# A change to a kernel

A Trainium2 kernel in raw Bass. Each change is traced through the code before it is run; then its result is given, and at the end why.

## The inputs

The reference program's inputs, by name, type and shape:

~~~text
x: float32 [2, 256, 256]
ctx_768: float32 [2, 4096, 192]
mask_BxS_bf1: bool [2, 256]
mask_BxS2_bf1: bool [2, 4096]
L0_xattn_Wq: float32 [256, 256]
L0_xattn_bq: float32 [256]
L0_xattn_Wk: float32 [192, 256]
L0_xattn_bk: float32 [256]
L0_xattn_Wv: float32 [192, 256]
L0_xattn_bv: float32 [256]
L0_xattn_Wo: float32 [256, 256]
L0_xattn_bo: float32 [256]
L0_attn_Uq: float32 [8, 32, 32]
L0_attn_Vq: float32 [8, 32, 32]
L0_attn_bq: float32 [8, 32]
L0_attn_Uk: float32 [8, 32, 32]
L0_attn_Vk: float32 [8, 32, 32]
L0_attn_bk: float32 [8, 32]
L0_attn_Uv: float32 [8, 32, 32]
L0_attn_Vv: float32 [8, 32, 32]
L0_attn_bv: float32 [8, 32]
L0_ffn_gate_w: float32 [16, 256]
L0_ffn_w1: float32 [16, 256, 128]
L0_ffn_w3: float32 [16, 256, 128]
L0_ffn_w2: float32 [16, 128, 256]
L1_xattn_Wq: float32 [256, 128]
L1_xattn_Wk: float32 [192, 128]
L1_xattn_Wv: float32 [192, 256]
L1_xattn_W_film_in: float32 [256, 512]
L1_xattn_b_film_in: float32 [512]
L1_xattn_W_film_out: float32 [256, 512]
L1_xattn_b_film_out: float32 [512]
L1_xattn_g_norm_in: float32 [256]
L1_xattn_b_norm_in: float32 [256]
L1_xattn_g_norm_out: float32 [256]
L1_xattn_b_norm_out: float32 [256]
L1_xattn_g_ffn: float32 [256]
L1_xattn_b_ffn: float32 [256]
L1_xattn_W1: float32 [256, 1024]
L1_xattn_b1: float32 [1024]
L1_xattn_W2: float32 [1024, 256]
L1_xattn_b2: float32 [256]
L1_xattn_log_dt: float32 [256]
L1_xattn_A_re: float32 [256, 64]
L1_xattn_A_im: float32 [256, 64]
L1_xattn_C_re: float32 [256, 64]
L1_xattn_C_im: float32 [256, 64]
L1_xattn_D_skip: float32 [256]
L1_xattn_mod_gate: float32 []
L1_attn_W_Q: float32 [8, 256, 32]
L1_attn_W_K: float32 [8, 256, 32]
L1_attn_W_V: float32 [8, 256, 32]
L1_attn_W_G: float32 [256, 256]
L1_attn_W_O: float32 [256, 256]
L1_attn_gn_weight: float32 [256]
L1_attn_gn_bias: float32 [256]
L1_ffn_W: float32 [32, 256, 256]
L1_ffn_b: float32 [32, 256]
L1_ffn_ids: int32 [8]
L1_ffn_weights: float32 [8]
~~~

## The kernel

This version passes the check below. Parts that the changes do not touch are left out, as marked.

~~~python
import math
import numpy as np
import concourse.bass as bass
from concourse import mybir
F32 = mybir.dt.float32
BF16 = mybir.dt.bfloat16
F32R = mybir.dt.float32r
I32 = mybir.dt.int32
U8 = mybir.dt.uint8
BYTES = {F32: 4, F32R: 4, BF16: 2, I32: 4, U8: 1}
ALU = mybir.AluOpType
ACT = mybir.ActivationFunctionType
AX = mybir.AxisListType
P = 128
D = 256
# ... lines 16 to 18 left out
S = 256
# ... lines 20 to 37 left out
    def up(self, ins, by=1):
        self.n += by
        return ins.then_inc(self.sem, by)
    def at(self, n):
        return self.sem, self.base + n
# ... lines 43 to 45 left out
    def do(self, ins, flag=None):
        flag = flag or self.own
# ... lines 48 to 52 left out
    def then(self, ins, flag=None):
# ... lines 54 to 73 left out
def build(nc, ins, out):
    pe, act, dve, pool, sp = nc.tensor, nc.scalar, nc.vector, nc.gpsimd, nc.sync
# ... lines 76 to 78 left out
    def sb(name, shape, dt=F32):
        size = -(-math.prod(shape[1:]) * BYTES[dt] // 32) * 32
        spot[0] += size
        assert spot[0] <= END, (name, spot[0] - END)
        return nc.alloc_sbuf_tensor_at(name, shape, dt, offset=spot[0] - size)
    def phase_begins(at=None):
# ... lines 85 to 95 left out
    def flag(name):
        f = Flag(*idle.pop(0)) if idle else Flag(nc.alloc_semaphore(name), 0)
        flags[-1].append(f)
        return f
# ... lines 100 to 108 left out
    bank = nc.alloc_psum_tensor("bank", [P, 8, 512], F32)
# ... lines 110 to 133 left out
        ident_made.up(pool.affine_select(out=ident[:, :], in_=ident[:, :], compare_op=ALU.not_equal, fill=1.0,
                                         base=0, pattern=[[-1, P]], channel_multiplier=1))
# ... lines 136 to 161 left out
    def turn_scalar(k, banks=(0, 1)):
        for kt in range(2):
            act.wait_ge(*turned.at(2 * k + kt + 1))
            xT_made.up(act.copy(xT[:, kt, :], bank[:, banks[kt], :]))
# ... lines 166 to 179 left out
    NSTATE, LA, LB = 64, 32, 8
    W2S = 2 * NSTATE
# ... lines 182 to 185 left out
    Bp = [sb(f"Bp{c}", [P, 4, LB, 32]) for c in "ri"]
    spot[0] = END - 2 * S2 * 4
    Ap = [sb(f"Ap{c}", [P, 4, LA, 32]) for c in "ri"]
# ... lines 189 to 192 left out
    are, aim, cre, cim = (sb(n, [P, 2, NSTATE]) for n in ("are", "aim", "cre", "cim"))
    wch = [sb(f"wch{c}", [P, 2, NSTATE]) for c in "ri"]
# ... lines 195 to 230 left out
    def s4_tensor():
        pe.wait_ge(*wch_made.at(4))
        for k, src in enumerate(s4_src):
# ... lines 234 to 239 left out
    def s4_scalar():
        for k, dst in enumerate(s4_dst):
# ... lines 242 to 244 left out
            s4T_made.up(act.copy(dst[:, :], bank[:, 7, k % 4 * P:(k % 4 + 1) * P]))
# ... lines 246 to 250 left out
    spot[0] = LATER + 2 * 4 * LB * 32 * 4
# ... lines 252 to 284 left out
    q_stack_d = nc.dram_tensor("q_stack_d", [NH, NROW, S], F32).ap()
    k_parts_d = nc.dram_tensor("k_parts_d", [NB * D, 2, S2], F32).ap()
    k1_parts_d = nc.dram_tensor("k1_parts_d", [NB * P, 2, S2], F32).ap()
# ... lines 288 to 291 left out
    ctx_turned, c_high, c_low, k_made, v_made, kh_done, kl_done, v_copied, v1_made = (flag(n) for n in (
        "ctx_turned", "c_high", "c_low", "k_made", "v_made", "kh_done", "kl_done", "v_copied", "v1_made"))
# ... lines 294 to 297 left out
    def load_key_parts(queue, p, a, q):
        cols = slice(q * 1024, (q + 1) * 1024)
# ... lines 300 to 315 left out
    def keys_sync():
# ... lines 317 to 321 left out
        for name, at, n in WEIGHTS:
# ... lines 323 to 339 left out
        for n in range(NBLK):
# ... lines 341 to 343 left out
            cols = slice(blk * BLK, (blk + 1) * BLK)
# ... lines 345 to 375 left out
    def keys_scalar():
# ... lines 377 to 381 left out
        def split_turned(n):
# ... lines 383 to 386 left out
            c_high.up(act.copy(ch[j][:, :], bank[:, 0, :]))
            c_high.up(act.copy(c2[j][0:DCM, :], bank[0:DCM, 1, :]))
        def copy_values(n, h):
# ... lines 390 to 393 left out
            v_copied.up(act.copy(V[:, c0:c0 + 2, :, 0:D0], bank[:, 5, :].rearrange("p (c h d) -> p c h d", c=2, h=H0)))
        def key_high(n, m):
# ... lines 396 to 400 left out
            else:
                kh_done.up(act.copy(kparts[n % 2][:, m, 0, :], bank[:, 2 + m, :]))
        act.wait_ge(*w_in_f.at(16 * 9))
        w_high.up(act.copy(w1h[:, :], wraw1[:, :]))
        w_high.up(act.copy(w2h[:, :], wraw2[:, :]))
        split_turned(0)
        act.wait_ge(*bias_in.at(32))
        for n in range(NBLK):
# ... lines 409 to 412 left out
            if n in (3, 4):
                act.wait_ge(*turned.at(n - 2))
                xT_made.up(act.copy(xT[:, n - 3, :], bank[:, 7, :]))
# ... lines 416 to 424 left out
    def keys_pool():
# ... lines 426 to 431 left out
        for j, q in enumerate(qs):
# ... lines 433 to 444 left out
    def keys_vector():
# ... lines 446 to 488 left out
        for n in range(NBLK):
            first_max(n, "A")
# ... lines 491 to 495 left out
            first_max(n, "B")
# ... lines 497 to 512 left out
    def keys_tensor():
# ... lines 514 to 554 left out
        def first_max(n, where):
# ... lines 556 to 567 left out
            for a in range(2):
                rows = slice(HALF_P * a, HALF_P * a + NROW)
# ... lines 570 to 574 left out
        for n in range(NBLK):
# ... lines 576 to 582 left out
            def keys(m, at):
                if n:
                    pe.wait_ge(*kl_done.at(3 * (n - 1) + m + 1))
                for k, (w, c) in enumerate(products):
                    t = pe.matmul(bank[:, 2 + m, :], w[:, at:at + P], c[:, :], start=(k == 0), stop=(k == 4))
                k_made.up(t)
            def values(h):
                if n or h:
                    pe.wait_ge(*v_copied.at(2 * n + h))
                for q in (2 * h, 2 * h + 1):
                    o = bank[:, 5, (q % 2) * D:(q % 2 + 1) * D]
                    for k, (w, c) in enumerate(products):
# ... lines 595 to 598 left out
            first_max(n, "A")
# ... lines 600 to 605 left out
            first_max(n, "B")
# ... lines 607 to 619 left out
        nmax_made.up(dve.tensor_reduce(nmax[:, :, :].rearrange("p t (a m) -> p a t m", a=2)[:, :, :, MAX_ROW],
                                       rmax[p % 2][:, :, :, :], AX.X, ALU.max, negate=True))
    phase_merges()
    NP_ = NH // 2
    G = 8
    UNITS = 32
    LEAD = 5
    TURN0, TURN1 = 1, 12
    PB = NP_ // 2
    spot[0] = kparts_at
    ks[0] = sb("ks0", [P, S2], F32R)
    s1, s2 = (sb(n, [P, 4, LA // 4, 32]) for n in ("s1", "s2"))
    assert spot[0] <= kparts_at + 2 * 3 * 2 * BLK * 4
    pT = sb("pT", [P, 8, 2 * S])
    sums = sb("sums", [P, NP_ - 1, P])
    wo, bob = sb("wo", [P, 2, D]), sb("bob", [P, 1, D])
    oT = sb("oT", [P, 2 * S])
    rden = sb("rden", [P, NP_, 4])
# ... lines 638 to 643 stand in the diff
    wo_in, aoc_made, x_biased = flag("wo_in"), flag("aoc_made"), flag("x_biased")
    def steps_of(m, u):
        return [(m, u)] + [(m - 1, "rows")] * (u == 1 and m > 1)
    def begun(p, j):
        return 16 * p + (min(1 + 2 * j, j + 1 + LEAD) if p == 0 else j + 1 + LEAD)
    def ahead(p, j):
        out = []
        for i in range(begun(p, j - 1) if p or j else 0, begun(p, j)):
            m, u = 1 + i // 16, i % 16
            out += steps_of(m, u) if m < NP_ else [(NP_ - 1, "rows")] * (m == NP_ and u == 1)
        return out
    def beside(p, j):
        out = ahead(p, j) + [(p - 1, "sums")] * (j == 4 and p == NP_ - 1)
        return out + [(j // TURN1, "turned")] * (p == NP_ - 1 and j in (TURN0, TURN1))
    passing = [(0, "rows")]
    for p in range(NP_):
        for j in range(16):
            passing += beside(p, j)
    passing += [(NP_ - 1, "sums")]
    place = {what: at for at, what in enumerate(passing)}
    def powers_pool():
# ... lines 665 to 703 left out
        keep(Ap[0][:, :, 0, :], AR)
        keep(Ap[1][:, :, 0, :], AI)
        keep(Bp[0][:, :, 1, :], a[0][:, :])
        keep(Bp[1][:, :, 1, :], a[1][:, :])
        gps.then(pool.memset(Bp[0][:, :, 0, :], 1.0))
        gps.then(pool.memset(Bp[1][:, :, 0, :], 0.0))
# ... lines 710 to 714 left out
        def extend(pw, m, cur):
            zb = [q[:, :].rearrange("p (q a g) -> p q a g", q=4, a=1).to_broadcast([P, 4, min(m, LA // 4), 32]) for q in zz[cur]]
            for lo in range(0, m, LA // 4):
                n = min(m, LA // 4)
                cmul(pw[0][:, :, m + lo:m + lo + n, :], pw[1][:, :, m + lo:m + lo + n, :],
                     pw[0][:, :, lo:lo + n, :], pw[1][:, :, lo:lo + n, :],
                     zb[0], zb[1], s1[:, :, 0:n, :], s2[:, :, 0:n, :])
        cur = 0
        for m in (2, 4):
            cur = square(cur)
            extend(Bp, m, cur)
        for m in (1, 2, 4, 8, 16):
            cur = square(cur)
            extend(Ap, m, cur)
        powers_made.up(pool.tensor_scalar(Bp[1][:, :, :, :], Bp[1][:, :, :, :], -1.0, 0.0, ALU.mult, ALU.add))
        pool.wait_ge(*powers_made.at(1))
# ... lines 731 to 737 left out
        at = place[p, "rows"]
# ... lines 739 to 749 left out
    def add_rows(p):
        at = place[p, "rows"]
        rows = slice(0, HALF_P + MAX_ROW + 1)
# ... lines 753 to 756 left out
        max_read.up(t)
    def heads_sync():
        def load_queries(p):
            if p >= 3:
                sp.wait_ge(*st_made.at(UNITS * (p - 2)))
            load_pair_queries(sp, p)
        def load_keys(p, q):
            if p >= 3:
                sp.wait_ge(*st_made.at(UNITS * (p - 2) + 8 * (q + 1)))
            for a in range(2):
                load_key_parts(sp, p, a, q)
        for q in range(2, 4):
            load_keys(1, q)
        for j in range(2):
            sp.wait_ge(*kparts_out[j].at(48 * (NBLK // 2)))
        load_key_ones(sp, 2)
        for q in range(4):
            load_keys(2, q)
# ... lines 775 to 784 stand in the diff
            if u == 0:
                pe.wait_ge(*query_in[p % 3].at(32 * (p // 3 + 1)))
                if p < 3:
                    pe.wait_ge(*kones_in[p % 2].at(32))
            if u % 4 == 0:
                pe.wait_ge(*key_in[p % 2][c // 2].at(96 * (p // 2 + 1)))
            if at >= 2:
                pe.wait_ge(*max_read.at(at - 1))
            for a in range(2):
                rows = slice(HALF_P * a, HALF_P * a + NROW)
                t = pe.matmul(bank[:, 2 * (at % 2) + a, :], qs[p % 3][rows, qt * P:(qt + 1) * P],
                              keys_of(p)[rows, c * 512:(c + 1) * 512], start=True, stop=True)
            max_made.up(t)
        def add_quarters(p):
            at = place[p, "sums"]
            pe.wait_ge(*oT_copied.at(p + 1))
            pe.wait_ge(*max_read.at(at - 1))
            max_made.up(fold_quarters(bank[:, 2 * (at % 2), 0:P]))
# ... lines 803 to 810 left out
        def turn_sums(b):
# ... lines 812 to 815 left out
            for i, p in enumerate(range(b * PB, min((b + 1) * PB, NP_ - 1))):
                t = pe.transpose(bank[:, 2 * (at % 2) + i // 4, i % 4 * P:(i % 4 + 1) * P], sums[:, p, :], ident[:, :])
            max_made.up(t)
        def scores(p, j):
# ... lines 820 to 826 left out
            for c in range(2):
                k0 = (2 * j + c) * P
                for a in range(2):
                    rows = slice(HALF_P * a, HALF_P * a + NROW)
# ... lines 831 to 901 left out
    def heads_scalar():
# ... lines 903 to 908 left out
        def sum_out(p):
# ... lines 910 to 912 left out
            oT_copied.up(act.copy(oT[:, :], bank[:, 7, :]))
# ... lines 914 to 921 left out
        xT_made.up(act.copy(xT[:, :, S:2 * S], bank[:, 1, :].rearrange("p (k n) -> p k n", k=2)))
    def heads_vector():
# ... lines 924 to 947 left out
        def divide_turned(b):
            at = place[b, "turned"]
            p0, p1 = b * PB, min((b + 1) * PB, NP_ - 1)
            if b == 0:
                dve.wait_ge(*powers_made.at(1))
# ... lines 953 to 968 left out
        for p, u in passing[1:]:
            if u == "rows":
                add_rows(p)
            elif u == "turned":
                divide_turned(p)
            elif u == "sums" and p < NP_ - 1:
                take_sums(p)
                if p == NP_ - 2:
                    add_batch(0)
            elif u == "sums":
                divide_last()
            else:
                max_step(p, u)
        add_batch(1)
    run(keys_sync, keys_vector, keys_scalar, keys_pool, keys_tensor)
    run(heads_sync, powers_pool, heads_vector, heads_scalar, heads_tensor)
    phase_ends()
# ... lines 986 to 991 stand in the diff
    film = sb("film", [P, 2, 2, 2 * D])
# ... lines 993 to 998 stand in the diff
    w13p = [sb(f"w13p{j}", [P, 2, 2, 2, FI], F32R) for j in range(WB)]
    w2p = [sb(f"w2p{j}", [P, 2, D], F32R) for j in range(WB)]
    gwr = sb("gwr", [NE, D])
    gwT = sb("gwT", [P, 2, NE])
    w_in = [flag(f"w_in{i}") for i in range(WB)]
    gate_in, wh_split, wl_split = flag("gate_in"), flag("wh_split"), flag("wl_split")
    mask_d = nc.dram_tensor("mask_d", [NB, S2], F32).ap()
    mask_in, mrow_made, mask_stored = flag("mask_in"), flag("mrow_made"), flag("mask_stored")
    wv_in, film_w_in, wv_turned, wvT_made, wvf_made, wvf_copied, wvf_stored = (flag(n) for n in (
        "wv_in", "film_w_in", "wv_turned", "wvT_made", "wvf_made", "wvf_copied", "wvf_stored"))
    def load_expert(e):
        for k, w in enumerate((ins["L0_ffn_w1"], ins["L0_ffn_w3"])):
            w_in[e % WB].up(sp.dma_start(w13[e % WB][:, k, :, :], w[e].rearrange("(k p) i -> p k i", p=P)), 16)
        w_in[e % WB].up(sp.dma_start(w2e[e % WB][:, :], ins["L0_ffn_w2"][e]), 16)
    def expert_high(e):
        j = e % WB
        act.wait_ge(*w_in[j].at(48 * (e // WB + 1)))
        wh_split.up(act.copy(w13p[j][:, 0, :, :, :], w13[j][:, :, :, :]))
        wh_split.up(act.copy(w2p[j][:, 0, :], w2e[j][:, :]))
# ... lines 1018 to 1023 left out
    FILM_ROWS = (slice(0, P), slice(P, DC))
# ... lines 1025 to 1051 left out
    mA_zero, pick_made, sA_scored, mA_made, mA_turned, mT_made, sT_made, pA_made, oA_made, oA_divided, oA_turned, xA_added = (
        flag(n) for n in ("mA_zero", "pick_made", "sA_scored", "mA_made", "mA_turned", "mT_made", "sT_made", "pA_made",
                          "oA_made", "oA_divided", "oA_turned", "xA_added"))
    def low_sync():
        for c in "qkv":
            low_in.up(sp.dma_start(Un[c][:, :, :], ins["L0_attn_U" + c].rearrange("(m h) d r -> (h d) m r", m=2)), 16)
            low_in.up(sp.dma_start(Vn[c][:, :, :], ins["L0_attn_V" + c].rearrange("(m h) r d -> (h r) m d", m=2)), 16)
        for k, c in enumerate("qk"):
            lowb_in.up(sp.dma_start(lowb[:, k, :], ins["L0_attn_b" + c].rearrange("(m h) d -> (h d) m", m=2)), 16)
        lowb_in.up(sp.dma_start(lowbv[:, 0, :], ins["L0_attn_bv"].rearrange("h d -> (h d)").rearrange("(a n) -> a n", a=1)
                                .to_broadcast([P, D])), 16)
        mask_in.up(sp.dma_start(m8[:, :], ins["mask_BxS2_bf1"].rearrange("b (c n) -> (b c) n", c=P // NB)), 16)
        wv_in.up(sp.dma_start(wv1[:, :], ins["L1_xattn_Wv"][0:P, :]), 16)
        wv_in.up(sp.dma_start(wv2[:, :], ins["L1_xattn_Wv"][P:DC, :]), 16)
        gate_in.up(sp.dma_start(gwr[:, :], ins["L0_ffn_gate_w"]), 16)
        for k, n in enumerate(("in", "out")):
            film_w_in.up(sp.dma_start(film[:, k, :, :], halves("L1_xattn_W_film_" + n)), 16)
        for e in range(WB):
# ... lines 1070 to 1075 stand in the diff
        pool.wait_ge(*mA_zero.at(1))
        mrow_made.up(pool.tensor_scalar(mrow[:, :], m8[:, :], 1e18, -1e18, ALU.mult, ALU.add))
        pool.wait_ge(*lowb_in.at(48))
        pool.wait_ge(*ln_made.at(4 * 2))
        x_biased.up(pool.tensor_tensor(x[:, :, :], x[:, :, :], lowbv[:, :, :].to_broadcast([P, NT, D]), ALU.add))
# ... lines 1081 to 1086 stand in the diff
        for k, c in enumerate("qkv"):
            pe.wait_ge(*U_turned.at(k + 1))
            for m in range(2):
                for h in range(4):
                    r = slice(h * DA, (h + 1) * DA)
                    t = pe.matmul(bank[r, 2, (2 * k + m) * DA:(2 * k + m + 1) * DA], Vn[c][r, m, :], UT[c][r, m, :],
                                  start=True, stop=True)
        lowW_made.up(t)
        pe.wait_ge(*lowW_copied.at(1))
        for m in range(2):
            pe.wait_ge(*xT_made.at(5 + m))
            for k in range(2):
                for h in range(4):
# ... lines 1100 to 1105 stand in the diff
                    r, at = slice(h * DA, (h + 1) * DA), (2 * i + m) * DA
                    t = pe.matmul(bank[:, h, at:at + DA], xT[r, m, i * P:(i + 1) * P], lowW[r, 2, m, :],
                                  start=True, stop=True)
            lowv_made.up(t)
        def scores(i):
            b0 = 0 if i else 4
            if i == 0:
                for m in range(2):
                    pe.wait_ge(*qk_made[m].at(2))
            elif i == 1:
                pe.wait_ge(*vA_made.at(1))
            else:
                pe.wait_ge(*mA_made.at(i))
            for m in range(2):
                for h in range(4):
                    r = slice(h * DA, (h + 1) * DA)
                    t = pe.matmul(bank[:, b0 + h, m * S:(m + 1) * S], qk["q"][r, m, i * P:(i + 1) * P],
                                  qk["k"][r, m, i // 2 * S:(i // 2 + 1) * S], start=True, stop=True)
# ... lines 1124 to 1129 left out
        def key_scores(u):
# ... lines 1131 to 1136 left out
            q = slice(b * S, (b + 1) * S)
            for kc in range(2):
                for h in (h0, h0 + 1):
                    r = slice(h * DA, (h + 1) * DA)
                    pe.matmul(bank[:, 4 + h, kc * S:(kc + 1) * S], qk["k"][r, m, b * S + kc * P:b * S + (kc + 1) * P],
                              qk["q"][r, m, q], start=True, stop=False)
                for h in (h0, h0 + 1):
                    r = slice(h * DA, (h + 1) * DA)
                    t = pe.matmul(bank[:, 4 + h, kc * S:(kc + 1) * S], pick[r, m, :], mT[r, q], start=False, stop=True)
            sT_made.up(t)
        def weigh(b, m):
# ... lines 1148 to 1153 left out
            for kc in range(2):
                for to, row in ((m, 0), (2 + m, 1)):
                    for h in range(4):
                        r = slice(h * DA, (h + 1) * DA)
# ... lines 1158 to 1177 left out
        scores(2)
        pe.wait_ge(*wvT_made.at(2))
        key_scores(0)
        key_scores(1)
        scores(3)
        key_scores(2)
        key_scores(3)
        turn_maxima(1, 3)
        weigh(0, 0)
        key_scores(4)
        weigh(0, 1)
        key_scores(5)
        key_scores(6)
        key_scores(7)
        turn_out(0)
        weigh(1, 0)
        weigh(1, 1)
        film_products(0, 6)
# ... lines 1196 to 1201 stand in the diff
        for k in range(2):
            act.wait_ge(*low_up.at(2 + k + 1))
            if k == 0:
                act.wait_ge(*lowb_in.at(48))
                act.wait_ge(*lowq_scaled.at(1))
                qk_made[1].up(act.activation(qk["q"][:, 1, :], bank[:, 6, :], ACT.Identity, bias=lowb[:, 0, 1:2],
                                          scale=float(DA) ** -0.5))
            else:
                qk_made[1].up(act.activation(qk["k"][:, 1, :], bank[:, 7, :], ACT.Identity, bias=lowb[:, 1, 1:2]))
        act.wait_ge(*lowv_made.at(NT))
        vA_made.up(act.copy(vA[:, :, :, :].rearrange("p i (m h) d -> p h (i m) d", m=2),
                            bank[:, 0:4, 0:S].rearrange("p h (n d) -> p h n d", d=DA)))
        act.wait_ge(*wv_turned.at(1))
        wvT_made.up(act.copy(wvT[:, :, :].rearrange("p k c -> p (k c)"), bank[:, 5, 0:2 * DC]))
        wvT_made.up(act.copy(gwT[:, :, :].rearrange("p a b -> p (a b)"), bank[:, 5, 2 * DC:2 * DC + 2 * NE]))
        def copy_maxima(b, at):
            act.wait_ge(*mA_turned.at(b + 1))
            mT_made.up(act.copy(mT[:, b * S:(b + 1) * S], bank[:, at, 0:S]))
# ... lines 1220 to 1236 left out
        for k in range(2):
            act.wait_ge(*wvf_made.at(k + 1))
            wvf_copied.up(act.copy(wvf1[:, k, :], bank[:, 6 + k, :]))
    def low_vector():
# ... lines 1241 to 1251 left out
        for k, c in enumerate("qk"):
# ... lines 1253 to 1287 left out
    weight = sb("weight", [P, NT, NE])
    nm, den = sb("nm", [P, NT]), sb("den", [P, NT])
    xTp = sb("xTp", [P, 2, 2, T], F32R)
    gate = [sb(f"gate{j}", [P, T]) for j in range(2)]
    hid = [sb(f"hid{j}", [P, T]) for j in range(2)]
    hidp = [sb(f"hidp{j}", [P, 2, T], F32R) for j in range(3)]
    PRODUCTS = ((0, 0), (1, 0), (0, 1))
    lg_made, nm_made, prob_made, gu_made, gate_done, hid_done, y_made, y_added = (flag(n) for n in (
        "lg_made", "nm_made", "prob_made", "gu_made", "gate_done", "hid_done", "y_made", "y_added"))
    xh_split, xl_split, hh_split, hl_split = (flag(n) for n in ("xh_split", "xl_split", "hh_split", "hl_split"))
    def moe_sync():
        for e in range(WB, NE):
            sp.wait_ge(*wl_split.at(2 * (e - WB + 1)))
            sp.wait_ge(*wh_split.at(2 * (e - WB + 1)))
            load_expert(e)
            if e == 6:
                sp.wait_ge(*wvf_copied.at(4))
                wvf_stored.up(sp.dma_start(wvf_d[0:P], wvf1[:, :, :]), 16)
# ... lines 1306 to 1311 stand in the diff
        turn_tensor(tokens_of(xn))
        film_products(1, 4, (1,))
        pe.wait_ge(*xT_made.at(8))
        for i in range(NT):
            for kt in range(2):
                t = pe.matmul(bank[:, 7, i * NE:(i + 1) * NE], xT[:, kt, i * P:(i + 1) * P], gwT[:, kt, :],
                              start=(kt == 0), stop=(kt == 1))
        lg_made.up(t)
        def up(e):
            b0 = 2 * (e % 3)
            pe.wait_ge(*wh_split.at(2 * e + 1))
            pe.wait_ge(*wl_split.at(2 * e + 1))
            if e >= 3:
                pe.wait_ge(*hid_done.at(e - 2))
            for k in range(2):
                for n, (wp, xp) in enumerate(PRODUCTS):
                    for kt in range(2):
                        t = pe.matmul(bank[:, b0 + k, :], w13p[e % WB][:, wp, k, kt, :], xTp[:, xp, kt, :],
                                      start=(n == 0 and kt == 0), stop=(n == 2 and kt == 1))
            gu_made.up(t)
        def down(e):
# ... lines 1333 to 1336 left out
            for i in range(NT):
                if i % 2 == 0 and e:
                    pe.wait_ge(*y_added.at(NT * (e - 1) + i + 2))
                for n, (hp, wp) in enumerate(PRODUCTS):
# ... lines 1341 to 1357 left out
    def moe_scalar():
        norm_scalar(2)
        def copy_film(k):
            act.wait_ge(*wvf_made.at(3 + k))
            wvf_copied.up(act.copy(wvf2[:, k, :], bank[0:DCM, 4 + k, :]))
        copy_film(0)
        for kt in range(2):
            act.wait_ge(*turned.at(2 * 3 + kt + 1))
            xT_made.up(act.copy(xT[:, kt, :], bank[:, kt, :]))
            xh_split.up(act.copy(xTp[:, 0, kt, :], bank[:, kt, :]))
# ... lines 1368 to 1376 left out
        def high(e):
# ... lines 1378 to 1380 left out
            hh_split.up(act.copy(hidp[e % 3][:, 0, :], hid[e % 2][:, :]))
# ... lines 1382 to 1431 left out
                    dve.wait_ge(*y_made.at(2 * e + i // 2 + 1))
                y_added.up(dve.scalar_tensor_tensor(x[:, i, :], bank[:, 6 + i // 2, (i % 2) * D:(i % 2 + 1) * D],
                                                    weight[:, i, e:e + 1], x[:, i, :], ALU.mult, ALU.add))
        for e in range(2):
            times_gate(e)
            low(e)
        for e in range(NE):
            if e + 2 < NE:
                times_gate(e + 2)
            add(e)
            if e + 2 < NE:
                low(e + 2)
        dve.wait_ge(*y_added.at(NT * NE))
    run(moe_sync, moe_vector, moe_pool, moe_scalar, moe_tensor)
    phase_ends()
    phase_ends()
    H1, D1, KTOP = 4, 32, 32
    MASK_ROW = 3 * D1
# ... lines 1450 to 1456 stand in the diff
    HID = 4 * D
    MT = HID // P
    NAMES = ("g_norm_out", "b_norm_out", "D_skip", "b2")
    K1s = [sb(f"K1s{h}", [P, S2], F32R) for h in range(H1)]
    ahead_top = spot[0]
    spot[0] = ahead_top - H1 * S2 * 4
    tabs = sb("tabs", [P, 4, 2, S])
    wvf1, wvf2 = sb("wvf1_", [P, 2, 2 * D]), sb("wvf2_", [DCM, 2, 2 * D])
    gb = sb("gb", [P, 2, 2 * D])
    vecs = sb("vecs", [P, len(NAMES), D])
    W1 = sb("W1", [P, 2, HID])
    xh = sb("xh", [P, NT, D])
    c0T = [sb("c0T1", [P, T]), sb("c0T2", [DCM, T])]
    W2 = sb("W2", [P, MT, D])
    xt = sb("xt", [P, NT, D])
    KT = sb("KT", [P, 2, D])
    mgate = sb("mgate", [P, 1])
# ... lines 1474 to 1479 left out
    work = [sb(f"work{i}", [P, S2]) for i in range(3)]
    prepared = spot[0]
    spot[0] = prepared - S2 * 4
    xt_, xh_, norm_in = sb("xt_", [P, NT, D]), sb("xh_", [P, NT, D]), sb("norm_in", [P, 2, D])
    assert spot[0] <= prepared
    spot[0] = LATER + 2 * 4 * LB * 32 * 4
    wq1, wq3 = sb("wq1", [P, 2, P]), sb("wq3", [P, 2 * H1, 3, D1])
    assert spot[0] <= END - 2 * S2 * 4
    spot[0] = prepared
    k1_in = [[flag(f"k1_in{h}{k}") for k in range(4)] for h in range(H1)]
    wq1_in, norm_in_in, wq3_made, qone_made, q1_made, q1_high, q1_low, xh_made1, x_kept = (flag(n) for n in (
        "wq1_in", "norm_in_in", "wq3_made", "qone_made", "q1_made", "q1_high", "q1_low", "xh_made1", "x_kept"))
    def load_keys1(b, h, k):
        cols = slice(k * 1024, (k + 1) * 1024)
        r = slice(b * P + h * D1, b * P + (h + 1) * D1)
        for s, part in enumerate((0, 1, 0)):
            k1_in[h][k].up(sp.dma_start(K1s[h][s * D1:(s + 1) * D1, cols].bitcast(F32), k1_parts_d[r, part, cols]), 16)
# ... lines 1497 to 1516 stand in the diff
            load_keys1(0, 0, k)
        for k, n in enumerate(("g_norm_in", "b_norm_in")):
            norm_in_in.up(sp.dma_start(norm_in[:, k, :], row("L1_xattn_" + n).to_broadcast([P, D])), 16)
        for h in range(1, H1):
            for k in range(4):
                load_keys1(0, h, k)
        sp.wait_ge(*xh_made1.at(2))
        for k, a in enumerate((xt_, xh_)):
            x_kept.up(sp.dma_start(xkeep_d[k], a[:, :, :]), 16)
    def prep_pool():
        qone_made.up(pool.memset(qs1[MASK_ROW:NROW1, :, :].bitcast(F32), 1.0))
        pool.wait_ge(*wq1_in.at(16))
        pool.wait_ge(*qone_made.at(1))
        wq3_made.up(pool.tensor_scalar(wq3[:, :, :, :], wq1[:, :, :].rearrange("p k (h a d) -> p (k h) a d", h=H1, a=1)
                                       .to_broadcast([P, 2 * H1, 3, D1]), 1.0, 0.0, ALU.mult, ALU.add))
        pool.wait_ge(*norm_in_in.at(32))
        pool.wait_ge(*wq3_made.at(1))
        pool.wait_ge(*ln_made.at(4 * 5))
        xh_made1.up(pool.tensor_tensor(xh_[:, :, :], xh_[:, :, :], norm_in[:, 0:1, :].to_broadcast([P, NT, D]), ALU.mult))
# ... lines 1536 to 1543 stand in the diff
        for kt in range(2):
            t = pe.matmul(bank[0:MASK_ROW, 4 + h, :], wq3[:, kt * H1 + h, :, :].rearrange("p a d -> p (a d)"), xT[:, kt, :],
                          start=(kt == 0), stop=(kt == 1))
        q1_made.up(t)
    def query_high(h):
        act.wait_ge(*q1_made.at(h + 1))
        q1_high.up(act.activation(qs1[0:MASK_ROW, h:NB * H1:H1, :], bank[0:MASK_ROW, 4 + h, :].rearrange("p (b s) -> p b s", b=NB),
                                  ACT.Identity, scale=1.0 / math.sqrt(D1)))
    def query_low(h):
        low = slice(2 * D1, MASK_ROW)
        dve.wait_ge(*q1_high.at(h + 1))
        q1_low.up(dve.scalar_tensor_tensor(qs1[low, h:NB * H1:H1, :], bank[low, 4 + h, :].rearrange("p (b s) -> p b s", b=NB),
# ... lines 1556 to 1562 stand in the diff
        vec.wait()
        norm_vector(xh_, xt_)
    run(prep_sync, prep_pool, prep_vector, prep_scalar, prep_tensor)
    NG, NGQ = 40, 10
    edge = [g // NGQ * 1024 + g % NGQ * 1024 // NGQ for g in range(NG)] + [S2]
    NQ = 8
    NEX = 12
    NCN = 4
    LOW, LOW_EDGE, FAR = -3e38, -2e38, 2.0 ** 60
    STEEP, DEEP = 2.0 ** 36, 2.0 ** 60
    NCAND = 7
    below = sb("below", [P, S2], BF16)
    minus = sb("minus", [P, P], BF16)
    cand = sb("cand", [P, NG, 8])
    cleft = sb("cleft", [P, NG * 8])
    top = [sb(f"top{j}", [P, KTOP]) for j in range(2)]
    count, steep = sb("count", [P, 1]), sb("steep", [P, 2])
    over_i = [sb(f"over_i{j}", [1, 1], I32) for j in range(2)]
    ntop, steep_thr, rim = sb("ntop", [P, 2]), sb("steep_thr", [P, 2]), sb("rim", [P, 2, 2])
# ... lines 1582 to 1604 left out
    def nth_added(t):
        return 3 * (t // H1) + t % H1
    LAST = NTL - 1
    LATE = NTL - 2
    def pieces_of(s, k):
        return ([("cut", s - 2, k)] * (2 <= s <= NTL) + [("new", s + 1, k)] * (s + 1 < NTL)
                + [("cut", LAST, k - 1)] * (s == NTL and k > 0))
    order = [("new", 0, k) for k in range(4)]
    for s in range(NTL + 1):
        for k in range(4):
            order += pieces_of(s, k)
    order += [("cut", LAST, 3)]
    nth = {what: at for at, what in enumerate(order)}
    quads = {}
    for grp in range(NGRP - 1):
        first = 4 * grp + 6
        spots = [(first + j // 2, j % 2 * 2) for j in range(NQ)]
        if grp == NGRP - 2:
# ... lines 1623 to 1638 stand in the diff
            cn_in[at % NCN].up(sp.dma_start(cn[at % NCN][:, :, :],
                                            ctxn_d[at // (2 * NQ)][:, at % NQ * 4:at % NQ * 4 + 4, :]), 16)
        for at in range(NCN):
            load_context(at)
        def after_cut(t):
            sp.wait_ge(*s_made.at(nth["cut", t, 3] + 1))
        at = NCN
        for s in range(6, NTL + 1):
            if s < 6 + H1:
                for k in range(4):
                    sp.wait_ge(*s_made.at(nth["cut", s - 2, k] + 1))
                    load_keys1(1, s - 6, k)
            if s == NTL - 1:
                after_cut(LAST - 3)
                for k in range(4):
                    tabs_in.up(sp.dma_start(tabs[:, k, :, :], ins["dft"][k].rearrange("(t p) n -> p t n", p=P)), 16)
            if s == NTL:
                after_cut(LAST - 2)
                film_in.up(sp.dma_start(wvf1[:, :, :], wvf_d[0:P]), 16)
                film_in.up(sp.dma_start(wvf2[:, :, :], wvf_d[P:DC]), 16)
                for k, n in enumerate(("in", "out")):
                    film_in.up(sp.dma_start(gb[:, k, :], row("L1_xattn_b_film_" + n).to_broadcast([P, 2 * D])), 16)
                for k, n in enumerate(NAMES):
# ... lines 1662 to 1672 left out
        sp.wait_ge(*K_stored.at(16 * 8))
        KT_in.up(sp.dma_start(KT[:, :, :], K_d.rearrange("(t p) d -> p t d", p=P)), 16)
# ... lines 1675 to 1678 left out
        for k, n in enumerate(("g_ffn", "b_ffn")):
# ... lines 1680 to 1682 left out
    def best_tensor():
        def piece(what, t, k):
            b, qt, h = t // 8, t // H1 % 2, t % H1
            at = nth[what, t, k]
            q = slice(qt * P, (qt + 1) * P)
# ... lines 1688 to 1699 left out
            for c in range(2):
                keys = slice((2 * k + c) * 512, (2 * k + c + 1) * 512)
# ... lines 1702 to 1719 left out
                pe.wait_ge(*aT_made.at(at))
            pe.wait_ge(*over_in.at(over_summed.n))
            for c in range(4):
                k0 = (4 * n + c) * P
                m = pe.transpose(bank[:, 6, c * P:(c + 1) * P], total[grp % 3][:, k0:k0 + P], ident[:, :])
            total_turned.up(m)
        def weigh_quad(grp, n):
            at = NQ * grp + n
            pe.wait_ge(*aT_made.at(at + 1))
            pe.wait_ge(*cn_in[at % NCN].at(16 * (at // NCN + 1)))
            if n == 0 and grp:
                pe.wait_ge(*c0_copied.at(grp))
            for c in range(4):
                m = pe.matmul(bank[:, 7, grp % 2 * 256:grp % 2 * 256 + DC], aT[at % 2][:, c, :], cn[at % NCN][:, c, :],
                              start=(n == 0 and c == 0), stop=(n == NQ - 1 and c == 3))
            c0_made.up(m)
        pe.wait_ge(*qone_made.at(1))
        query_product(0)
# ... lines 1738 to 1755 stand in the diff
                    if s == 1:
                        pe.wait_ge(*q1_low.at(H1))
                    sum_over(s - 1)
                    sums_now = False
# ... lines 1760 to 1772 stand in the diff
                turn_quad(*quads[g])
            if g + 1 in quads and g not in quads:
                turn_quad(*quads[g + 1])
        piece("cut", LAST, 3)
        for n in range(NQ):
            turn_quad(NGRP - 1, n)
            if n:
                weigh_quad(NGRP - 1, n - 1)
        weigh_quad(NGRP - 1, NQ - 1)
        for i in range(NT):
            pe.wait_ge(*c0_copied.at(i + 1))
            for k, (lo, n) in enumerate(((0, P), (P, DCM))):
                m = pe.transpose(bank[0:n, 4 + k, i * P:(i + 1) * P], c0[:, i, lo:lo + n], ident[:, :])
                if i == NT - 1:
                    c0_turned.up(m)
    def best_scalar():
        def copy_scores(t, k):
            at = nth["new", t, k]
# ... lines 1791 to 1798 left out
            s_taken.up(act.copy(home(t)[:, k * 1024:(k + 1) * 1024], bank[:, b0:b0 + 2, :].rearrange("p c n -> p (c n)")))
# ... lines 1800 to 1810 left out
        def mark_below(t, k, n):
# ... lines 1812 to 1814 left out
            part = slice(k * 1024, (k + n) * 1024)
# ... lines 1816 to 1825 left out
        def copy_quad(grp, n):
# ... lines 1827 to 1830 left out
            aT_made.up(act.copy(xT[:, at % 2, :], bank[:, 6, :]))
        act.preload_act_table_set("natural_log_exp_and_others")
        query_high(0)
        query_high(1)
        copy_scores(0, 0)
        copy_scores(0, 1)
        query_high(2)
        copy_scores(0, 2)
        copy_scores(0, 3)
        query_high(3)
        for s in range(NTL + 1):
            for k in range(4):
                if 4 * s + k in quads:
                    copy_quad(*quads[4 * s + k])
                for what, t, piece in pieces_of(s, k):
                    if what == "new":
                        copy_scores(t, piece)
                    else:
                        exps(t, piece)
# ... lines 1850 to 1856 stand in the diff
                    if k == 1:
                        sum_best(s - 1)
                    if k == 2:
                        log_sum(s - 1)
                    if k == 3:
                        exp_bias(s - 1)
                if s == NTL:
                    if k < 3:
                        mark_below(s - 1, k, 1)
                    if k == 0:
                        sum_best(s - 1)
                        log_sum(s - 1)
                        exp_bias(s - 1)
        exps(LAST, 3)
        for n in range(NQ):
            copy_quad(NGRP - 1, n)
        for k, n in enumerate((P, DCM)):
            act.wait_ge(*c0_turned.at(k + 1))
            c0T_made.up(act.copy(c0T[k][:, :], bank[0:n, 4 + k, :]))
    def best_vector():
# ... lines 1877 to 1921 left out
        def add_late(t, k):
            part = slice(k * 1024, (k + 1) * 1024)
# ... lines 1924 to 1929 left out
        def copy_c0(grp):
            dve.wait_ge(*c0_made.at(NQ * (grp + 1)))
            if grp == 0:
                dve.wait_ge(*tmask_made.at(1))
                dve.wait_ge(*K_stored.at(16 * 8))
# ... lines 1935 to 1963 left out
    def best_pool():
# ... lines 1965 to 1967 left out
        def mark_last(t):
            j, part = t % 2, slice(3 * 1024, 4 * 1024)
# ... lines 1970 to 1975 left out
        for t in range(NTL):
# ... lines 1977 to 1986 left out
            for k in range(4):
                if k == MARK_AT:
                    mark_last(t + 1)
                part = slice(k * 1024, (k + 1) * 1024)
# ... lines 1991 to 2012 left out
    def ret_load_sync():
# ... lines 2014 to 2029 left out
        for k, n in enumerate(("weight", "bias")):
# ... lines 2031 to 2061 left out
    VEC = {n: vecs[:, k, :] for k, n in enumerate(NAMES)}
# ... lines 2063 to 2113 left out
        def up(m):
            if m >= 2:
                pe.wait_ge(*ffh_made.at(m - 1))
            for kt in range(2):
                t = pe.matmul(bank[:, 2 + m % 2, :], W1g[:, kt, m * P:(m + 1) * P], xT[:, kt, :], start=(kt == 0), stop=(kt == 1))
            ff_up.up(t)
# ... lines 2120 to 2128 left out
    def film_scalar():
        for c in range(2):
            act.wait_ge(*Kf_made.at(c + 1))
            Kf_copied.up(act.copy(Kf[:, c, :, :].rearrange("p f d -> p (f d)"), bank[:, c, :]))
# ... lines 2133 to 2221 left out
    rot_made, rot_crossed, rot_done, v_made, v_copied, g_made, g_done, centred = (flag(n) for n in (
        "rot_made", "rot_crossed", "rot_done", "v_made", "v_copied", "g_made", "g_done", "centred"))
# ... lines 2224 to 2237 left out
    def ret_pool():
        for k, (c, m) in enumerate(ROTATED):
            pool.wait_ge(*rot_crossed.at(k + 1))
            rot_done.up(pool.tensor_tensor(qkr[c][:, m, :], qkr[c][:, m, :], rsh[k % 2][:, :], ALU.add))
        for b in range(NB):
            pool.wait_ge(*g_done.at(b + 1))
            for k, dst in enumerate((gnw, gnb)):
# ... lines 2245 to 2247 left out
    def ret_tensor():
# ... lines 2249 to 2256 left out
        for k, (c, m) in enumerate(ROTATED):
# ... lines 2258 to 2268 left out
        def scores(n):
# ... lines 2270 to 2272 left out
            for lo, w, at in ((0, 2 * P, 0), (P, P, 2 * P)):
                for h in range(4):
                    r = slice(h * DR, (h + 1) * DR)
# ... lines 2276 to 2278 left out
        def weigh(n):
# ... lines 2280 to 2283 left out
            for lo, kt, c in ((0, 0, slice(0, 2)), (P, 1, slice(2, 3))):
                for h in range(4):
                    cols = slice((4 * m + h) * DR, (4 * m + h + 1) * DR)
# ... lines 2287 to 2334 left out
    def ret_scalar():
        for kt in range(2):
            act.wait_ge(*mix_turned.at(kt + 1))
            wmT_made.up(act.copy(wmT[:, kt, :], bank[:, 4 + kt, 0:D]))
# ... lines 2339 to 2341 left out
        for b in range(NB):
            act.wait_ge(*v_made.at(b + 1))
            v_copied.up(act.copy(vr[:, 2 * b:2 * b + 2, :].rearrange("p t d -> p (t d)"), bank[:, 6 + b, :]))
# ... lines 2345 to 2347 left out
        def copy_turned(n):
# ... lines 2349 to 2351 left out
            yT_copied.up(act.copy(yT[n % 2][:, :], bank[:, 4 + n % 2, 0:S]))
# ... lines 2353 to 2358 left out
        def copy_batch(b, from_bank, turned_, done):
            act.wait_ge(*turned_.at(b + 1))
            done.up(act.copy(xT[:, :, b * S:(b + 1) * S], bank[:, from_bank, :].rearrange("p (k n) -> p k n", k=2)))
# ... lines 2362 to 2378 left out
    def ret_vector():
# ... lines 2380 to 2384 left out
        for k, (c, m) in enumerate(ROTATED):
# ... lines 2386 to 2441 left out
def kernel(**inputs):
# ... lines 2443 to 2447 left out
    for name in inputs:
# ... lines 2449 to 2454 left out
        aps[name] = nc.dram_tensor("in_" + name, a.shape, mybir.dt.from_np(a.dtype), kind="ExternalInput").ap()
    for name, a in constants().items():
        arrays["in_" + name] = a
        aps[name] = nc.dram_tensor("in_" + name, a.shape, mybir.dt.from_np(a.dtype), kind="ExternalInput").ap()
    out = nc.dram_tensor("out_x", (NB, S, D), F32, kind="ExternalOutput").ap()
# ... lines 2460 to 2462 left out
~~~

## The check

Each version is built for the chip and then run in the instruction-level simulator with its race detector on. The run must end, and the outputs must be finite and agree with the reference within bounds. A version can fail by a data race, a semaphore race, a deadlock, NaN or inf, wrong values, a read of memory that it has not written, or a refusal by the build. The simulator fills memory that was never written with NaN and refuses most reads of bytes that still belong to an earlier tile.

## Change 1, to the kernel above

~~~diff
--- before.py
+++ after.py
@@ -638,6 +638,10 @@
     aoc = s1[:, :, :, :].rearrange("p i a g -> p i (a g)")
     assert spot[0] <= rmax_at, spot[0]
     powers_made, pv_zeroed = (flag(n) for n in ("powers_made", "pv_zeroed"))
+    halves_out, halves_in = flag("halves_out"), flag("halves_in")
+    SWAP_OUT, SWAP_IN = 10, 11
+    swap_d = [[nc.dram_tensor(f"swap{n}{c}_d", [NSTATE, 4 * w * 32], F32).ap() for c in range(2)]
+              for n, w in (("A", LA), ("B", LB))]
     max_made, max_read = (flag(n) for n in ("max_made", "max_read"))
     st_made, p_made, pv_made, oT_copied, den_made, o_done = (flag(n) for n in (
         "st_made", "p_made", "pv_made", "oT_copied", "den_made", "o_done"))
@@ -775,10 +779,23 @@
         sp.wait_ge(*st_made.at(1))
         wo_in.up(sp.dma_start(wo[:, :, :], halves("L0_xattn_Wo")), 16)
         wo_in.up(sp.dma_start(bob[:, 0, :], row("L0_xattn_bo").to_broadcast([P, D])), 16)
+        def half_of(pw, c):
+            return pw[c][(1 - c) * NSTATE:(2 - c) * NSTATE, :, :, :].rearrange("p q a g -> p (q a g)")
         for p in range(3, NP_):
             load_queries(p)
             for q in range(4):
                 load_keys(p, q)
+            if p == SWAP_OUT:
+                sp.wait_ge(*powers_made.at(1))
+                for n, pw in enumerate((Ap, Bp)):
+                    for c in range(2):
+                        halves_out.up(sp.dma_start(swap_d[n][c], half_of(pw, c)), 16)
+            if p == SWAP_IN:
+                sp.wait_ge(*halves_out.at(64))
+                for n, pw in enumerate((Ap, Bp)):
+                    for c in range(2):
+                        halves_in.up(sp.dma_start(half_of(pw, c), swap_d[n][1 - c]), 16)
+        sp.wait_ge(*halves_in.at(64))
     def heads_tensor():
         def max_step(p, u):
             at, c, qt = place[p, u], u // 2, u % 2
@@ -986,6 +1003,14 @@
     phase_ends()
     HA, DA = 8, 32
     NU = 2 * NT
+    K_BANK, LOW_BANK, IN_LOW, IN_PREP = 7, 3, 4, 10
+    def kernel_piece(n, k_bank):
+        for i in range(4 * n, 4 * n + 4):
+            hs, g = i // 32, i % 32
+            for q in range(4):
+                m = pe.matmul(bank[32 * q:32 * q + LA, k_bank, i * LB:(i + 1) * LB],
+                              Ap[hs][:, q, :, g], Bp[hs][:, q, :, g], start=True, stop=True)
+        return m
     phase_begins()
     m8, mrow = sb("m8", [P, NB * S2 // P], U8), sb("mrow", [P, NB * S2 // P])
     wv1, wv2 = sb("wv1", [P, D]), sb("wv2", [DCM, D])
@@ -993,6 +1018,10 @@
     wvT = sb("wvT", [P, 2, DC])
     wvf1, wvf2 = sb("wvf1", [P, 2, 2 * D]), sb("wvf2", [DCM, 2, 2 * D])
     wvf_d = nc.dram_tensor("wvf_d", [DC, 2, 2 * D], F32).ap()
+    K_d = nc.dram_tensor("K_d", [S, D], F32).ap()
+    K_rows = K_d.rearrange("(a b) d -> a b d", b=LB)
+    kst0 = sb("kst0", [P, LB, 4 * IN_LOW])
+    K0_stored = flag("K0_stored")
     NE, FI, TOP, PAD, WB = 16, 128, 4, 4, 4
     w13 = [sb(f"w13_{i}", [P, 2, 2, FI]) for i in range(WB)]
     w2e = [sb(f"w2e_{i}", [P, D]) for i in range(WB)]
@@ -1070,6 +1099,10 @@
             load_expert(e)
         sp.wait_ge(*mrow_made.at(1))
         mask_stored.up(sp.dma_start(mask_d.rearrange("b (c n) -> (b c) n", c=P // NB), mrow[:, :]), 16)
+        sp.wait_ge(*K0_copied.at(1))
+        for q in range(4):
+            K0_stored.up(sp.dma_start(K_rows[:, :, q * 32:q * 32 + 4 * IN_LOW], kst0[32 * q:32 * q + LA, :, :]), 16)
+    K0_made, K0_copied = flag("K0_made"), flag("K0_copied")
     def low_pool():
         mA_zero.up(pool.memset(mA[:, :, :], 0.0))
         pool.wait_ge(*mask_in.at(16))
@@ -1081,6 +1114,9 @@
         for e in range(WB):
             expert_low(e)
     def low_tensor():
+        for n in range(IN_LOW):
+            m = kernel_piece(n, LOW_BANK)
+        K0_made.up(m)
         pe.wait_ge(*ln_made.at(4 * 2))
         turn_tensor(tokens_of(xn))
         pe.wait_ge(*low_in.at(16 * 6))
@@ -1100,6 +1136,7 @@
                     r = slice(h * DA, (h + 1) * DA)
                     t = pe.matmul(bank[r, 4 + 2 * m + k, :], lowW[r, k, m, :], xT[r, m, :], start=True, stop=True)
                 low_up.up(t)
+        pe.wait_ge(*K0_copied.at(1))
         for i in range(NT):
             for m in range(2):
                 for h in range(4):
@@ -1196,6 +1233,9 @@
         turn_out(1)
     def low_scalar():
         norm_scalar(1)
+        act.wait_ge(*K0_made.at(1))
+        K0_copied.up(act.copy(kst0[:, :, :].rearrange("p b g -> p g b"),
+                              bank[:, LOW_BANK, 0:4 * IN_LOW * LB].rearrange("p (g b) -> p g b", b=LB)))
         turn_scalar(2)
         act.wait_ge(*lowW_made.at(1))
         lowW_copied.up(act.copy(lowW[:, :, :, :].rearrange("p c m d -> p (c m d)"), bank[:, 2, 0:6 * DA]))
@@ -1306,6 +1346,7 @@
                 wvf_stored.up(sp.dma_start(wvf_d[P:DC], wvf2[:, :, :]), 16)
         sp.wait_ge(*mask_stored.at(16))
         sp.wait_ge(*wvf_stored.at(32))
+        sp.wait_ge(*K0_stored.at(64))
     def moe_tensor():
         film_products(1, 4, (0,))
         pe.wait_ge(*ln_made.at(4 * 3))
@@ -1450,7 +1491,6 @@
     NROW1 = MASK_ROW + 1
     NTL, NGRP = NB * 2 * H1, NB * 2
     xkeep_d = nc.dram_tensor("xkeep_d", [2, P, NT, D], F32).ap()
-    K_d = nc.dram_tensor("K_d", [S, D], F32).ap()
     film_in, tabs_in, vecs_in, ff_in, ff2_in, KT_in = (flag(n) for n in (
         "film_in", "tabs_in", "vecs_in", "ff_in", "ff2_in", "KT_in"))
     phase_begins()
@@ -1497,20 +1537,10 @@
         k1_in[h][k].up(sp.dma_start(K1s[h][MASK_ROW:NROW1, cols].bitcast(F32), mask_d[b:b + 1, cols]), 16)
     kst = xn[:, 0:2, :].rearrange("p i d -> p (i d)").rearrange("p (t b g) -> p t b g", t=2, b=LB)
     K_made, K_copied, K_stored = flag("K_made"), flag("K_copied"), flag("K_stored")
-    def kernel_sixteenth(at, k_bank):
-        for i in range(4 * at, 4 * at + 4):
-            hs, g = slice(i // 32 * NSTATE, (i // 32 + 1) * NSTATE), i % 32
-            for c in range(2):
-                for q in range(4):
-                    m = pe.matmul(bank[32 * q:32 * q + LA, k_bank, i * LB:(i + 1) * LB],
-                                  Ap[c][hs, q, :, g], Bp[c][hs, q, :, g], start=(c == 0), stop=(c == 1))
-        if at % 8 == 7:
-            K_made.up(m)
-    def copy_kernel(k_bank):
-        act.wait_ge(*K_made.at(2))
-        for t in range(2):
-            K_copied.up(act.copy(kst[:, t, :, :].rearrange("p b g -> p g b"),
-                                 bank[:, k_bank, 256 * t:256 * (t + 1)].rearrange("p (g b) -> p g b", b=LB)))
+    def copy_kernel(n, i0, i1, k_bank):
+        act.wait_ge(*K_made.at(n + 1))
+        K_copied.up(act.copy(kst[:, i0 // 32, :, i0 % 32:i0 % 32 + i1 - i0].rearrange("p b g -> p g b"),
+                             bank[:, k_bank, i0 * LB:i1 * LB].rearrange("p (g b) -> p g b", b=LB)))
     def prep_sync():
         wq1_in.up(sp.dma_start(wq1[:, :, :], halves("L1_xattn_Wq")), 16)
         for k in range(4):
@@ -1536,8 +1566,14 @@
         pool.wait_ge(*xh_made1.at(1))
         xh_made1.up(pool.tensor_tensor(xh_[:, :, :], xh_[:, :, :], norm_in[:, 1:2, :].to_broadcast([P, NT, D]), ALU.add))
     def prep_tensor():
+        for n in range(IN_LOW, 8):
+            m = kernel_piece(n, K_BANK)
+        K_made.up(m)
         pe.wait_ge(*ln_made.at(4 * 4))
         turn_tensor(tokens_of(xt_))
+        for n in range(8, IN_PREP):
+            m = kernel_piece(n, K_BANK - 1)
+        K_made.up(m)
         pe.wait_ge(*wq3_made.at(1))
         pe.wait_ge(*xT_made.at(10))
     def query_product(h):
@@ -1556,7 +1592,9 @@
                                            1.0 / math.sqrt(D1), qs1[low, h:NB * H1:H1, :], ALU.mult, ALU.subtract))
     def prep_scalar():
         norm_scalar(3)
+        copy_kernel(0, 4 * IN_LOW, 32, K_BANK)
         turn_scalar(4)
+        copy_kernel(1, 32, 4 * IN_PREP, K_BANK - 1)
         norm_scalar(4)
     def prep_vector():
         norm_vector(xt_, x)
@@ -1623,16 +1661,15 @@
             spots = [(first, 0), (first, 2)] + [(first + 1, k) for k in range(4)] + [(first + 2, k) for k in range(2)]
         for n, (s, k) in enumerate(spots):
             quads[4 * s + k] = (grp, n)
-    K_BANK, MINUS_TURN, K_LAST, MARK_AT = 7, 5, 11, 3
-    sixteenths = (0, 0, 0, 2, 1, 3, 2, 2, 2, 2, 1, 1)
+    MINUS_TURN, MARK_AT = 5, 3
+    K_FIRST, K_LAST = 3, 3 + 15 - IN_PREP
     def best_sync():
         tm_in.up(sp.dma_start(tm8[:, :], ins["mask_BxS_bf1"].rearrange("b (t p) -> p (b t)", p=P)), 16)
-        for t in range(2):
-            sp.wait_ge(*K_copied.at(t + 1))
+        for t, g0 in enumerate((4 * IN_LOW, 0)):
+            sp.wait_ge(*K_copied.at(2 * t + 1))
             for q in range(4):
                 at = t * P + q * 32
-                K_stored.up(sp.dma_start(K_d.rearrange("(a b) d -> a b d", b=LB)[:, :, at:at + 32],
-                                         kst[32 * q:32 * q + LA, t, :, :]), 16)
+                K_stored.up(sp.dma_start(K_rows[:, :, at + g0:at + 32], kst[32 * q:32 * q + LA, t, :, g0:32]), 16)
         def load_context(at):
             if at >= NCN:
                 sp.wait_ge(*c0_made.at(at - NCN + 1))
@@ -1738,18 +1775,18 @@
         query_product(1)
         piece("new", 0, 0)
         piece("new", 0, 1)
+        pe.wait_ge(*K_copied.at(2))
         query_product(2)
         pe.wait_ge(*q1_low.at(2))
         piece("new", 0, 2)
         piece("new", 0, 3)
         query_product(3)
-        pe.wait_ge(*powers_made.at(1))
         for g in range(4 * (NTL + 1)):
             s, k = g // 4, g % 4
             if g == 2 * 4:
                 pe.wait_ge(*minus_made.at(1))
             if g == K_LAST + 1:
-                pe.wait_ge(*K_copied.at(2))
+                pe.wait_ge(*K_copied.at(3))
             sums_now = s > 0 and k == (s < NTL)
             for what in pieces_of(s, k):
                 if sums_now and what[0] == "new":
@@ -1760,13 +1797,12 @@
                 piece(*what)
             if sums_now:
                 sum_over(s - 1)
-            if g <= K_LAST:
-                if g == 3:
+            if K_FIRST <= g <= K_LAST:
+                if g == K_FIRST:
                     pe.wait_ge(*q1_low.at(H1))
-                for n in range(sum(sixteenths[:g]), sum(sixteenths[:g + 1])):
-                    if n == 8:
-                        pe.wait_ge(*K_made.at(1))
-                    kernel_sixteenth(n, K_BANK)
+                m = kernel_piece(IN_PREP + g - K_FIRST, K_BANK)
+                if g == K_LAST:
+                    K_made.up(m)
             if g - 1 in quads:
                 weigh_quad(*quads[g - 1])
             if g in quads and g - 1 in quads:
@@ -1850,7 +1886,7 @@
                 if 4 * s + k == MINUS_TURN:
                     minus_made.up(act.activation(minus[:, :], identb[:, :], ACT.Identity, scale=-DEEP))
                 if 4 * s + k == K_LAST:
-                    copy_kernel(K_BANK)
+                    copy_kernel(2, 4 * IN_PREP, 64, K_BANK)
                 if 1 <= s < NTL:
                     if k % 2:
                         mark_below(s - 1, k - 1, 2 if k == 1 else 1)
~~~

### Trace

**Step 1, the diff in order.**
- Heads declarations: flags `halves_out` and `halves_in`, four DRAM buffers `swap_d`, `SWAP_OUT, SWAP_IN = 10, 11`.
- `heads_sync`: at p 10 it stores half of each Ap/Bp tensor, at p 11 it loads them back crossed, and a last wait follows.
- `kernel_piece(n, k_bank)`: 16 matmuls, one per (i, q), over all 128 partitions.
- `K_d` moves up; `K_rows`, `kst0` (512 B per partition) and `K0_stored` are new.
- Low phase: pieces 0..3 into bank 3, flags `K0_made` and `K0_copied`, a copy to `kst0`, four stores, and a PE wait before lowv.
- `moe_sync` gains a wait on `K0_stored`.
- Prep: pieces 4..7 in bank 7 and 8..9 in bank 6, with two `copy_kernel` calls.
- Best: pieces 10..15 in bank 7 at g 3..8; stores split by `g0`; PE waits renumbered; `powers_made` and `K_made.at(1)` waits removed.

**Step 2, are the halves crossed correctly?** `half_of(pw, 0)` is pw[0][64:128], the real part of the second half. `half_of(pw, 1)` is pw[1][0:64], the imaginary part of the first. Loading takes `swap_d[n][1 - c]`, so pw[0][64:128] receives imag of half 0 and pw[1][0:64] receives real of half 1. Afterwards pw[0] = re0|im0 and pw[1] = re1|im1. The old sum was re·re on 64 partitions plus im·(negated im) on the same 64; the new contraction over 128 rows with `Ap[hs]`, `Bp[hs]` is the same sum. The negation of Bp[1] precedes `powers_made`, hence the store. Values agree apart from rounding.

**Step 3, do the swap's DMAs race?** The stores follow `sp.wait_ge(*powers_made.at(1))`, whose increment sits on the pool's last write of Bp. Ap was written earlier on the same engine; each Q7 core takes its instructions in order over its own partitions, so completion of the last on all cores covers them. Ap is complete: index 0 by `keep`, then m = 1, 2, 4, 8, 16 reach 32. Bp has 0, 1, then 2..7. The loads wait for `halves_out.at(64)`, four DMAs of 16, the full count. The Trainium skill's DMA page says only the full count means the data landed, and this is the full count. Other readers of Ap in heads are not printed, except the pool's own earlier extends. The pool lines after its wait on `powers_made` are left out.

**Step 4, do p = 10 and 11 occur?** If NP_ were 8, the final wait on `halves_in` would hang. Each 64-partition half holds `NROW` rows. The layer 1 rows are 3·D1 + 1, and three parts of 32 would not fit in 64, so D0 is 16 at most. `copy_values` fills 512 columns as c=2 times H0·D0, so H0·D0 = 256 and H0 = 16. With NB = 2, NH = 32 and NP_ = 16. `turn_sums` agrees: PB = 8 gives i//4 in 0..1, two banks. So both trips run.

**Step 5, can SP stall for ever at p = 10?** It waits for the pool's powers; the printed pool lines wait for nothing that SP loads at p ≥ 11. A late power only delays loads. `halves_in.at(64)` ends the list.

**Step 6, what orders the first PE read of the swapped halves?** `low_tensor` begins with pieces and no wait. The end of `heads_sync` waits for 64 and the low phase is a later `run`. The bodies of `run` and `phase_ends` are left out; `moe_sync` and `moe_vector` also end in completion waits, which fit a join of engines in the `phase_ends()` after the run. With that join, the DMA data, bank 3's earlier readers and the removed `pe.wait_ge(*powers_made.at(1))` are all covered.

**Step 7, is the matmul legal?** lhsT is [128, 32], rhs [128, 8], output 32 partitions starting at 32q, columns i·8 to i·8+8, last 504..512. One bank, a legal column tile. Each has `start=True, stop=True`; clearing bits leaves earlier data, per the skill's PSUM page, and nothing accumulates across them.

**Step 8, low phase bank 3.** Pieces 0..3 give i 0..15, columns 0..127. ACT waits for `K0_made.at(1)` and copies [128, 16, 8] to `kst0` viewed g, b; shapes match. Meanwhile PE writes banks 0, 1 (turn), 2 (lowW), 4..7 (low_up). The next writer of bank 3 is lowv with h = 3, after `pe.wait_ge(*K0_copied.at(1))`. PE needs only ACT's earlier copies, and ACT needs only PE's very first work, so no cycle. `K0_copied` is assigned after `low_sync` is defined but before it runs.

**Step 9, kst0 to DRAM.** Each q stores [32, 8, 16] to columns q·32..q·32+16, four DMAs, waited at 64 in `moe_sync`. `kst0` is declared beside `wvf1`, which also lives into moe. Its 512 bytes cannot be totalled against the limit.

**Step 10, prep.** PE fills bank 7 columns 128..255 (i 16..31), `K_made` 1, then turns in banks 0 and 1, then bank 6 columns 256..319 (i 32..39), `K_made` 2. ACT: `norm_scalar(3)`, copy at 1, `turn_scalar(4)`, copy at 2, `norm_scalar(4)`. PE's `ln_made.at(16)` depends on the norm before the first copy, so no cycle. Does anything write xn, on which `kst` lies, in prep? The printed norms name `xt_`, `xh_` and x; the inside of `norm_scalar` is left out. Nothing printed touches xn there.

**Step 11, banks 4..7 of the queries.** `query_product(2)` overwrites bank 6 and `query_product(3)` bank 7; `pe.wait_ge(*K_copied.at(2))` stands before both. Pieces return to bank 7 at g = 3 after `q1_low.at(H1)`, which follows both reads of query 3.

**Step 12, best.** K_LAST = 3 + 15 − 10 = 8. g = 3 runs piece 10, g = 5 piece 12, g = 8 piece 15, and `K_made` becomes 3. `copy_kernel(2, 40, 64, 7)` waits for 3, reads columns 320..511, writes t = 1, g 8..31. PE waits `K_copied.at(3)` at g = 9, before any `weigh_quad` in bank 7 (first s is 6). At ACT step 8, its copy comes after `copy_scores` and `exps`; PE step 8 needs `minus_made` from step 5 and nothing printed from ACT after the copy.

**Step 13, stores.** t = 0 waits 1, writes group columns 16..31; t = 1 waits 3, writes 0..31. With `K0_stored` this covers all 64 i. Eight DMAs give `K_stored` 128, the value awaited. SP's wait lasts until step 8; contexts are first needed at step 25.

**Step 14, weighing.** No fault was found. The riskiest access is PE's read of swapped Ap/Bp at the head of `low_tensor`, closed by `sp.wait_ge(*halves_in.at(64))` together with the `phase_ends()` after the run. What remains is unseen: the space for `kst0`, `norm_scalar`'s scratch, `run` and `phase_ends`. The forecast is that the version should pass.

Verdict before the run: it passes the check (chance of passing: 86 in 100).

### Result

The version passed the check. It also gave the right result on a Trainium2 chip.

## Why change 1 passed

A near version failed with a data race:

~~~text
PsumBankConflict: PSUM bank conflict (core 0): PE WRITE(bank) and the earlier Activation READ(bank) both use PSUM bank 7, partitions 0-31, and nothing orders them: the earlier instruction is Activation instruction #757 and engine PE is only synchronized with Activation instructions through #756.
Prior Instruction I-10511 : ACT TensorCopy wait:S[v_copied]>=35 out=[dt.float32@xn_54_set+16:[[1024, 128], [1, 16], [32, 8]]] in=[dt.float32@bank_set+3712:[[4096, 128], [1, 128]]]  update:S[v1_made]++1
[cut]
~~~

From that version to this one:

~~~diff
--- before.py
+++ after.py
@@ -1538,8 +1538,8 @@
     kst = xn[:, 0:2, :].rearrange("p i d -> p (i d)").rearrange("p (t b g) -> p t b g", t=2, b=LB)
     K_made, K_copied, K_stored = flag("K_made"), flag("K_copied"), flag("K_stored")
-    def copy_kernel(n, i0, i1):
+    def copy_kernel(n, i0, i1, k_bank):
         act.wait_ge(*K_made.at(n + 1))
         K_copied.up(act.copy(kst[:, i0 // 32, :, i0 % 32:i0 % 32 + i1 - i0].rearrange("p b g -> p g b"),
-                             bank[:, K_BANK, i0 * LB:i1 * LB].rearrange("p (g b) -> p g b", b=LB)))
+                             bank[:, k_bank, i0 * LB:i1 * LB].rearrange("p (g b) -> p g b", b=LB)))
     def prep_sync():
         wq1_in.up(sp.dma_start(wq1[:, :, :], halves("L1_xattn_Wq")), 16)
@@ -1573,5 +1573,5 @@
         turn_tensor(tokens_of(xt_))
         for n in range(8, IN_PREP):
-            m = kernel_piece(n, K_BANK)
+            m = kernel_piece(n, K_BANK - 1)
         K_made.up(m)
         pe.wait_ge(*wq3_made.at(1))
@@ -1593,8 +1593,8 @@
     def prep_scalar():
         norm_scalar(3)
-        copy_kernel(0, 4 * IN_LOW, 32)
+        copy_kernel(0, 4 * IN_LOW, 32, K_BANK)
         turn_scalar(4)
+        copy_kernel(1, 32, 4 * IN_PREP, K_BANK - 1)
         norm_scalar(4)
-        copy_kernel(1, 32, 4 * IN_PREP)
     def prep_vector():
         norm_vector(xt_, x)
@@ -1776,9 +1776,9 @@
         piece("new", 0, 0)
         piece("new", 0, 1)
+        pe.wait_ge(*K_copied.at(2))
         query_product(2)
         pe.wait_ge(*q1_low.at(2))
         piece("new", 0, 2)
         piece("new", 0, 3)
-        pe.wait_ge(*K_copied.at(2))
         query_product(3)
         for g in range(4 * (NTL + 1)):
@@ -1887,5 +1887,5 @@
                     minus_made.up(act.activation(minus[:, :], identb[:, :], ACT.Identity, scale=-DEEP))
                 if 4 * s + k == K_LAST:
-                    copy_kernel(2, 4 * IN_PREP, 64)
+                    copy_kernel(2, 4 * IN_PREP, 64, K_BANK)
                 if 1 <= s < NTL:
                     if k % 2:
~~~

The easiest break was in prep, where PE fills kernel columns while ACT is still draining earlier ones. In the near version `kernel_piece(n, K_BANK)` for n = 8 and 9 wrote bank 7 after `turn_tensor`, with no wait on `K_copied`.

The message's read starts at element 3712 = 7·512 + 128 and takes 128 elements. That is `copy_kernel(0, 4 * IN_LOW, 32)`, columns 128..255. PE was ordered only through Activation #756, and the copy is #757. The PE instruction is not named; it is likely the first matmul of piece 8. Its columns (from 256) differ, but the PSUM page's rule is that two engines collide by bank and 32-partition quadrant, not by address.

This version writes those pieces with `m = kernel_piece(n, K_BANK - 1)`, bank 6, so ACT may still read bank 7. `copy_kernel(1, 32, 4 * IN_PREP, K_BANK - 1)` reads bank 6 after `K_made.at(2)`. `pe.wait_ge(*K_copied.at(2))` now stands before `query_product(2)`, the next printed writer of bank 6. ACT runs in order, so it also covers the bank 7 copy before `query_product(3)`. The simulator pass and the chip result agree with this.

The trace in hindsight. Steps 10 and 11 decided it: they place pieces 4..7 in bank 7 and 8..9 in bank 6, and put the `K_copied.at(2)` wait before both query products. Step 10 tested for a cycle and for other writers of xn, but never asked whether PE's second group could meet ACT's first copy, the risk the near run shows. Step 14 ranked the swapped halves first instead. The recounted numbers hold: columns 128..255 and 256..319, K_LAST 8, `K_stored` 128. Steps 3, 6, 9 and 10 leaned on left-out lines (pool tail, `run` and `phase_ends`, space, `norm_scalar`), and step 4 inferred NP_ = 16. The result settles the doubts about space, the phase join and xn for this version.

To carry over. When matmul groups are spread over a phase and ACT copies each out, check every later PE write against each unfinished copy by bank and quadrant, even at disjoint columns: it needs another bank or quadrant, a draining barrier of both engines in between, or a wait that covers that copy (for example on it, on a later ACT copy, or through another engine that waited for it).
